# A change to a kernel

A Trainium2 kernel in raw Bass for eight cores. Each change is traced through the code before it is run; then its result is given, and at the end why.

## The inputs

From the reference program:

~~~python
kernel_name = 'mk_adj_resnorm_d4_adj_r2_98d504'
~~~

The reference program's inputs, by name, type and shape, before any split over the cores:

~~~text
x: float32 [2048, 512]
adj: float32 [2048, 2048]
L1_gnn_rel_pair_index: int32 [10000, 2]
L1_gnn_Wq: float32 [512, 512]
L1_gnn_bq: float32 [512]
L1_gnn_Wk: float32 [512, 512]
L1_gnn_bk: float32 [512]
L2_gnn_adj_scaling_factor: float32 []
L2_gnn_weight: float32 [512, 512]
L2_gnn_wgt_alpha: float32 []
L2_gnn_act_alpha: float32 []
L2_gnn_act_alpha2: float32 []
L3_gnn_W_q: float32 [512, 512]
L3_gnn_b_q: float32 [512]
L3_gnn_W_k: float32 [512, 512]
L3_gnn_b_k: float32 [512]
L3_gnn_W_v: float32 [512, 512]
L3_gnn_b_v: float32 [512]
~~~

## The kernel

This version passes the check below. Parts that the changes do not touch are left out, as marked.

~~~python
from contextlib import ExitStack
import numpy as np
import concourse.bass as bass
import concourse.mybir as mybir
FP32 = mybir.dt.float32
FP16 = mybir.dt.float16
INT32 = mybir.dt.int32
ALU = mybir.AluOpType
ACT = mybir.ActivationFunctionType
AX = mybir.AxisListType
CORES = 8
P = 128
N = 2048
D = 512
T = N // P
OWN = T // CORES
K4 = D // P
HALF = N // 2
HT = HALF // P
# ... lines 20 to 30 left out
MAGIC = 12582912.0
ACT_STEPS = 15.0
# ... lines 33 to 49 left out
CHECKS_SECOND = [(n,) for n in range(4, 14)] + [(14, 15)]
WEIGHTS_AT = (12, 12, 14, 14)
WEIGHT_PARTS = ((0, 0), (0, 1), (1, 0), (1, 1))
VERDICT_AT = 4
CHOICE_AT = 11
Q_AT = 2
T_AT = 3
SCORES_AT = (5, 6)
def ds(i, n):
    return bass.ds(i, n)
def wait_apart(eng, semaphore, n, waited):
    eng.wait_ge(semaphore, n)
    eng.sem_inc(waited, 1)
def convolve(pe, mem, m, b, tiles):
    for k in tiles:
        for h in range(2):
            w = mem.big[:, ds(m, 1), (h * T + k) * P:(h * T + k + 1) * P].rearrange("p a b -> p (a b)")
            last = pe.matmul(mem.psum[:, b, :], w, mem.sup[:, k, :], start=(k == 0 and h == 0),
                             stop=(k == T - 1 and h == 1), skip_group_check=True)
    return last
def load_weights(eng, mem, a):
    for v, n in zip(mem.raw, ("W_q", "W_k", "W_vT")):
        eng.dma_start(v, a[n].rearrange("(k p) d -> p k d", p=P)).then_inc(mem.sem("weights_in"), 16)
def weights_high(act, mem, loaded):
    act.wait_ge(mem.sem("weights_in"), loaded)
    for v, pair in zip(mem.raw, mem.weight_pairs):
        act.activation(pair[:, 0], v, ACT.Copy, scale=S64).then_inc(mem.sem("weights_high"), 1)
def weights_low(dve, mem, pairs_before):
    for i, (v, pair) in enumerate(zip(mem.raw, mem.weight_pairs)):
        dve.wait_ge(mem.sem("weights_high"), pairs_before + i + 1)
        high, low = (pair[:, h].rearrange("p a b -> p (a b)") for h in range(2))
        dve.scalar_tensor_tensor(low, v.rearrange("p a b -> p (a b)"), S64, high, ALU.mult, ALU.subtract)\
            .then_inc(mem.sem("weights_low"), 1)
class Memory:
    def __init__(self, nc, ctx):
        self.nc, self.ctx, self.sems = nc, ctx, {}
        self.big = ctx.enter_context(nc.sbuf_tensor("big", [P, T, 4096], FP16))
        self.arena = ctx.enter_context(nc.sbuf_tensor("arena", [P, ARENA // 4], FP32))
        self.psum = ctx.enter_context(nc.psum_tensor("psum", [P, 8, 512], FP32))
# ... lines 89 to 95 stand in the diff
        self.at = 0
        self.minus_half = self.col()
        self.f_out = self.col()
        self.relation_cols = self.col(13)
        self.at_first = self.at
    def sem(self, name):
        if name not in self.sems:
            self.sems[name] = self.nc.alloc_semaphore(name=name)
        return self.sems[name]
    def clear_sems(self):
        self.nc.clear_and_free_semaphores(list(self.sems.values()))
        self.nc.all_engine_barrier()
# ... lines 108 to 114 stand in the diff
        assert at % 4 == 0 and at + size <= ARENA, (at, size)
        v = self.arena[:, at // 4:(at + size) // 4]
        if dt != FP32:
            v = v.bitcast(dt)
        if len(dims) > 1:
            n = "abcd"[:len(dims)]
            v = v.rearrange(f"p ({' '.join(n)}) -> p {' '.join(n)}", **dict(zip(n, dims)))
        return v
    def bank16(self, b, n=8):
        nb = n // 8
        return self.psum[:, b:b + nb, :].rearrange("p a b -> p (a b)").bitcast(FP16)\
            .rearrange("p (a b) -> p a b", a=n)
def structured(nc, mem, a, x2_dram, rows_dram, out, flag, out_stored, CT, CHUNKS):
    mem.at = mem.at_first
    SLOTS_CHOSEN = (CT - OWN) * P
    OTHERS = T - OWN
    CHUNK = CT * P // CHUNKS
    CJ = CHUNK // P
    scores_at = SCORES_AT[:CHUNKS - 1]
    psum, ident, carve, col = mem.psum, mem.ident, mem.carve, mem.col
    def S(name):
        return mem.sem(f"slots{CT}_{name}")
    flat = mem.big[:].rearrange("p a b -> p (a b)")
    B = flat[:, 0:T * N].rearrange("p (k n) -> p k n", n=N)
    pair_a = flat[:, T * N:T * N + 2 * T * D].rearrange("p (k h d) -> p k h d", h=2, d=D)
    pair_b = flat[:, T * N + 2 * T * D:T * N + 4 * T * D].rearrange("p (k h d) -> p k h d", h=2, d=D)
    v1, v2, v3 = pair_a, pair_b, pair_a
    unread = [pair_b[:, 4 * b:4 * b + 4].rearrange("p k h d -> p (k h d)").bitcast(FP32) for b in range(2)]
    part_sum = [pair_b[:, 8 + n].rearrange("p h d -> p (h d)").bitcast(FP32) for n in range(len(FILLERS))]
    fillers = {job[0][0]: (n, job[-1][2]) for n, job in enumerate(FILLERS)}
    qT = [pair_a[:, T - 2 + b, 0, :].rearrange("p (k c) -> p k c", c=P) for b in range(2)]
    x = carve(0, [T, D], FP32)
    x3 = carve(0, [T, 2, D], FP16)
    stage = [carve(32768 + 8192 * s, [N], FP32) for s in range(SLOTS)]
    wraw = pair_b[:, T - K4:T].rearrange("p k h d -> p (k h d)").bitcast(FP32).rearrange("p (k d) -> p k d", d=D)
    hbuf = [carve(57344 + 2048 * b, [D], FP32) for b in range(2)]
    qbuf, sbuf = carve(61440, [D], FP32), carve(63488, [D], FP32)
    r_row = carve(65536, [N], FP32)
    wq8 = carve(73728, [K4, D], FP16)
    ident_f, r_turned = carve(73728, [P], FP32), carve(74240, [P], FP32)[0:T, :]
    q16 = [carve(77824 + 1024 * b, [D], FP16) for b in range(2)]
# ... lines 156 to 161 left out
    far, place, fits = (carve(69792 + 64 * i, [OTHERS], FP32) for i in range(3))
    d_left, node_ids = carve(69984, [T], FP32), carve(70048, [T], FP32).bitcast(INT32)
    ones = carve(72704, [P], FP16)
    node_of = carve(72960, [CT - OWN], FP32).bitcast(INT32)
    d_sel, d_turned = carve(73056, [CT], FP32), carve(73120, [P], FP32)[0:CT, :]
    d_row = carve(CT * D * 4, [CT * P], FP32)
    gathered = carve((T - K4) * D * 4, [N], FP32)
    wq, wk = carve(32768, [2, K4, D], FP16), carve(40960, [2, K4, D], FP16)
    raw3 = carve(49152, [K4, D], FP32)
    q_pair, t_pair = carve(49152, [2, K4, OWN * P], FP16), carve(53248, [2, K4, OWN * P], FP16)
    rows = [carve(57344 + 4 * CT * P * i, [CT * P], FP32) for i in range(OWN)]
    h3buf = [carve(74752 + 2048 * b, [D], FP32) for b in range(2)]
    smask = [carve(at, [CHUNK], FP16) for at in (78848, 70656, 71680)]
    after = pair_b.rearrange("p k h d -> p (k h d)")
    xT = after[:, 0:2 * K4 * CT * P].rearrange("p (c n) -> p c n", n=CT * P)
    free = 2 * K4 * CT * P
    bT = [after[:, free + N * b:free + N * (b + 1)].rearrange("p (k c) -> p k c", c=P) for b in range(2)]
    b_slots = [after[:, free + 2 * N:free + 3 * N], carve(66560, [N], FP16)]
    free += 3 * N
    tmp = [after[:, free + 2 * OWN * P * b:free + 2 * OWN * P * (b + 1)].bitcast(FP32) for b in range(2)]
    def late(at, dims, dt):
        size = int(np.prod(dims)) * (1 if dt == FP16 else 2)
        assert at // 2 + size <= T * N
        v = flat[:, at // 2:at // 2 + size]
        v = v.bitcast(FP32) if dt == FP32 else v
        n = "abc"[:len(dims)]
        return v.rearrange(f"p ({' '.join(n)}) -> p {' '.join(n)}", **dict(zip(n, dims))) if len(dims) > 1 else v
    p_pair = [late(4 * CT * P * i, [2, CT * P], FP16) for i in range(OWN)]
    pT = [late(4 * CT * P * (OWN + i), [2, CT, P], FP16) for i in range(OWN)]
    wv_raw, wv = late(18432, [K4, D], FP32), late(26624, [2, K4, D], FP16)
    bv_raw, bv = late(34816, [D], FP32)[0:1, :], late(49152, [2, D], FP16)[0:1]
    att = [late(36864 + 2048 * i, [D], FP32) for i in range(OWN)]
    att_pair = [late(40960 + 2048 * i, [2, D], FP16) for i in range(OWN)]
    attT = [late(45056 + 2048 * i, [2 * K4, P], FP16) for i in range(OWN)]
    a_diag, r, d64, y_scale, e, dz = (col(T) for _ in range(6))
    row_sum, count, beta, miss, f_col = (col(T) for _ in range(5))
    alpha, newton, asym, lone = e, f_col, dz, a_diag
    deg = col()
# ... lines 200 to 205 stand in the diff
    b_q, b_k, b_k_pair = (row_sum[:, 0:K4], row_sum[:, K4:2 * K4],
                          row_sum[:, 2 * K4:3 * K4].bitcast(FP16).rearrange("p (h k) -> p h k", h=2))
    f_sel, fits_all = r[:, 0:CT], e[:, 0:1]
    ci, tops = y_scale[:, 0:2], e[:, 1:1 + CHUNKS * OWN]
    top_early, bias_early, bias_last, top = (dz[:, OWN * i:OWN * (i + 1)] for i in range(4))
    below, weight = dz[:, 4 * OWN:6 * OWN], dz[:, 6 * OWN:8 * OWN]
    totals = beta[:, 0:CHUNKS * OWN]
    total, part_total, inv, early_scale, last_scale = (a_diag[:, OWN * i:OWN * (i + 1)] for i in range(5))
    good_rows, top_good = wstats[:, T + 1:T + 2], wstats[:, T + 2:T + 4]
    def landed(n):
        return 16 * sum(2 if i < T else 1 for i in range(n % SLOTS, n + 1, SLOTS))
    CHECK = T
    LOADS = CHECK + 2 * T
    def turned_slot(i):
        return stage[(CHECK + 2 * i) % SLOTS][:, i * P:N]
    def plain_slot(i):
        return stage[(CHECK + 2 * i + 1) % SLOTS][:, i * P:N]
    def slot_free(n):
        if n < T:
            return [("row_sum", n + 1), ("B_made", n + 1)]
        i, plain = divmod(n - CHECK, 2)
        return [("miss" if plain else "asym", i + 1)]
    SECOND, THIRD = HT, HT + T
    FIRST_BANKS = (0, 1, 2, 4, 5, 6, 7, 0)
    def bank(s):
        if s < 0:
            return RESIDENT
        if s < SECOND:
            return FIRST_BANKS[s]
        return s % 3 if s < THIRD else (s - THIRD) % 2
    def bank_free(s):
        if s >= THIRD:
            m = s - THIRD
            return ("h_made", T - 1 + m) if m < 2 else ("h3_made", m - 1)
        if s < 0:
            return "part_sum", len(FILLERS)
        if s < SECOND + 3:
            users = [b for b in range(HT)] + [bank(n) for n in range(SECOND)]
# ... lines 244 to 250 left out
    EARLY = OWN * (CHUNKS - 1)
# ... lines 252 to 256 left out
    with nc.Block() as block:
# ... lines 258 to 306 left out
        @block.gpsimd
        def _(pool):
            jump_ahead(pool)
            step = [0]
            def chained(ins):
                step[0] += 1
                ins.then_inc(S("pool_chain"), 1)
                pool.wait_ge(S("pool_chain"), step[0])
            pool.memset(mem.minus_half, -0.5).then_inc(S("setup"), 1)
            pool.memset(ident[:], 0.0).then_inc(S("setup"), 1)
            pool.memset(mem.mean_matrix[:], 1.0 / P).then_inc(S("setup"), 1)
            pool.wait_ge(S("setup"), 3)
            pool.affine_select(out=ident[:], in_=ident[:], compare_op=ALU.not_equal, fill=1.0, base=0,
                               pattern=[[-1, P]], channel_multiplier=1).then_inc(S("setup"), 1)
            pool.wait_ge(S("diag_in"), 16)
            chained(pool.tensor_scalar(a_diag, a_diag, 1e-12, None, ALU.max))
            chained(pool.tensor_tensor(r, a_diag, mem.minus_half.to_broadcast([P, T]), ALU.pow))
            chained(pool.tensor_tensor(newton, r, r, ALU.mult))
            chained(pool.tensor_tensor(newton, newton, a_diag, ALU.mult))
            chained(pool.tensor_scalar(newton, newton, -0.5, 1.5, ALU.mult, ALU.add))
            pool.tensor_tensor(r, r, newton, ALU.mult).then_inc(S("r_made"), 1)
            pool.wait_ge(S("r_made"), 1)
            chained(pool.tensor_tensor(d64, a_diag, r, ALU.mult))
            chained(pool.tensor_scalar(y_scale, d64, 1.0 / S64, None, ALU.mult))
            pool.tensor_scalar(d64, d64, S64, None, ALU.mult).then_inc(S("d_made"), 1)
            pool.wait_ge(S("d_made"), 1)
            for k in range(T):
                c = slice(k, k + 1)
                pool.wait_ge(S("row_sum"), k + 1)
                chained(pool.tensor_scalar(deg, row_sum[:, c], 1.0, None, ALU.add))
                chained(pool.tensor_tensor(e[:, c], deg, mem.minus_half, ALU.pow))
                pool.tensor_tensor(dz[:, c], e[:, c], d64[:, c], ALU.mult).then_inc(S("dz"), 1)
                pool.wait_ge(S("dz"), k + 1)
            chained(pool.tensor_tensor(beta, e, r, ALU.mult))
            chained(pool.tensor_tensor(alpha, a_diag, e, ALU.mult))
            chained(pool.tensor_tensor(lone, row_sum, a_diag, ALU.subtract))
            pool.tensor_scalar(beta, beta, S64, None, ALU.mult).then_inc(S("u_scales"), 1)
            pool.wait_ge(S("w_var"), 1)
            pool.tensor_tensor(wtmp[2], wvar, mem.minus_half, ALU.pow).then_inc(S("w_rstd"), 1)
# ... lines 346 to 353 stand in the diff
                        .then_inc(S("choice_setup"), 1)
                    pool.memset(ones, 1.0).then_inc(S("choice_setup"), 1)
                    pool.iota(node_ids, pattern=[[P, T]], base=0, channel_multiplier=1).then_inc(S("choice_setup"), 1)
                    pool.memset(lower, 1.0).then_inc(S("choice_setup"), 1)
                    pool.wait_ge(S("choice_setup"), 4)
                    pool.affine_select(out=lower, in_=lower, compare_op=ALU.is_gt, fill=0.0, base=0,
                                       pattern=[[1, P]], channel_multiplier=-1).then_inc(S("choice_setup"), 1)
            def gather(t):
                if t >= CT:
                    return
                if t > OWN:
                    pool.wait_ge(S("b_slots"), t - OWN)
                pool.indirect_dma_start(gathered, None, a["adjT"],
                                        bass.IndirectOffsetOnAxis(ap=node_of[:, t - OWN:t - OWN + 1], axis=0))\
                    .then_inc(S("gathered"), 16)
            def x2_again(t):
                if t >= CT:
                    return
                pool.indirect_dma_start(x[:, t, :], None, x2_dram,
                                        bass.IndirectOffsetOnAxis(ap=node_of[:, t - OWN:t - OWN + 1], axis=0))\
                    .then_inc(S(f"x2_in{t}"), 16)
            pool.wait_ge(S("node_of"), 1)
            pool.wait_ge(S("h_made"), T)
            gather(OWN)
            gather(OWN + 1)
            for b in range(2):
                pool.wait_ge(S(f"x2_stored{b}"), 16 * (T // 2))
            x2_again(OWN)
            for m in range(CT + OWN):
                pool.wait_ge(S("aggr"), T + m + 1)
                chained(pool.tensor_scalar(ve, mv[:, 1:2], EPS if m < CT else S64 * S64 * EPS, None, ALU.add))
                pool.tensor_tensor(g, ve, mem.minus_half, ALU.pow).then_inc(S("rstd"), 1)
                pool.wait_ge(S("rstd"), T + m + 1)
                gather(m + OWN + 2)
                x2_again(m + OWN + 1)
        @block.scalar
        def _(act):
            jump_ahead(act)
            def summed(k):
# ... lines 393 to 395 left out
                act.activation(unread[k % 2], stage[k % SLOTS], ACT.Copy, accum_out=row_sum[:, k:k + 1])\
                    .then_inc(S("row_sum"), 1)
            def v1_high(k):
                act.wait_ge(S("dz"), k + 1)
                act.activation(v1[:, k, 0, :], x[:, k, :], ACT.Copy, scale=dz[:, k:k + 1]).then_inc(S("v1_high"), 1)
            def v2_high(i):
                act.wait_ge(S("w_made"), i + 1)
                if i == T - K4:
                    act.wait_ge(S("wq8"), 1)
                act.activation(v2[:, i, 0, :], hbuf[i % 2], ACT.Copy, scale=alpha[:, i:i + 1])\
                    .then_inc(S("v2_high"), 1)
            def squared(i):
                part = plain_slot(i)
                act.wait_ge(S("rho"), i + 1)
                act.activation(part, part, ACT.Square, bias=mem.minus_half).then_inc(S("squared"), 1)
                act.wait_ge(S("squared"), i + 1)
                act.activation(part, part, ACT.Square, bias=minus_quarter, accum_out=miss[:, i:i + 1])\
                    .then_inc(S("miss"), 1)
            act.wait_ge(S("setup"), 4)
            act.activation(quarter, mem.minus_half, ACT.Square).then_inc(S("quarter"), 1)
            act.wait_ge(S("quarter"), 1)
            act.activation(minus_quarter, quarter, ACT.Copy, scale=-1.0).then_inc(S("quarter"), 1)
            for k in range(T):
                summed(k)
                v1_high(k)
            act.wait_ge(S("quarter"), 2)
            for i in range(T):
                v2_high(i)
                if i - 1 in CHECKS_FIRST:
                    squared(CHECKS_FIRST[i - 1])
            def qT_out(m):
                act.wait_ge(S("qT_psum"), m + 1)
                if m >= 2:
                    act.wait_ge(S("sup_psum"), m - 1)
                act.activation(qT[m % 2], mem.bank16(4 + m % 2)[:, 0:K4, :], ACT.Copy).then_inc(S("qT_made"), 1)
            def support(m):
                act.wait_ge(S("sup_psum"), m + 1)
                if m >= 1:
                    act.wait_ge(S("v3_low"), m)
                act.activation(sbuf, psum[:, 6 + m % 2, :], ACT.Relu, scale=c_sup).then_inc(S("s_a"), 1)
            def v3_high(m):
                act.wait_ge(S("s_c"), m + 1)
                act.activation(v3[:, m, 0, :], sbuf, ACT.Copy, scale=d64[:, m:m + 1]).then_inc(S("v3_high"), 1)
            def weight_high(n, half):
# ... lines 440 to 452 stand in the diff
                if m >= 2:
                    support(m - 2)
                if 0 < m <= len(CHECKS_SECOND):
                    for n in CHECKS_SECOND[m - 1]:
                        squared(n)
                if m >= 2:
                    v3_high(m - 2)
                for part, at in zip(WEIGHT_PARTS, WEIGHTS_AT):
                    if m == at:
# ... lines 462 to 467 stand in the diff
            support(T - 1)
            v3_high(T - 1)
            def turned(t, n):
                if t >= CT:
                    return
                number = (t - OWN) * ROUNDS + n
                act.wait_ge(S("bT_psum"), number + 1)
                if n == 0 and t >= OWN + 2:
                    act.wait_ge(S("p3_done"), t - 1)
                    act.wait_ge(S("rows_made"), OWN * (t - 1))
                part = slice(T // ROUNDS * n, T // ROUNDS * (n + 1))
                act.activation(bT[t % 2][:, part, :], mem.bank16(6 + n), ACT.Copy).then_inc(S("b_turned"), 1)
            def x3_high(m):
                act.wait_ge(S("x3_made"), m + 1)
                act.activation(x3[:, m, 0, :], h3buf[m % 2], ACT.Copy).then_inc(S("x3_high"), 1)
            def xT_out(m):
                act.wait_ge(S("xT_psum"), m + 1)
                act.activation(xT[:, :, m * P:(m + 1) * P], mem.bank16(3), ACT.Copy).then_inc(S("xT_made"), 1)
            def high_of(pair, made, high, n):
                act.wait_ge(S(made), n + 1)
                act.activation(pair[:, 0, n, :], tmp[n % 2], ACT.Copy).then_inc(S(high), 1)
            for n in range(ROUNDS):
                turned(OWN, n)
            def numerators(n):
                i, c = UNITS[n]
                part = rows[i][:, c * CHUNK:(c + 1) * CHUNK]
                act.wait_ge(S("bias"), i + 1 if n < EARLY else OWN + i + 1)
                bias = (bias_early if n < EARLY else bias_last)[:, i:i + 1]
                act.activation(part, part, ACT.Exp, bias=bias, scale=1.0 / ZS,
                               accum_out=totals[:, CHUNKS * i + c:CHUNKS * i + c + 1]).then_inc(S("exp"), 1)
                act.wait_ge(S("exp"), n + 1)
                act.activation(p_pair[i][:, 0, c * CHUNK:(c + 1) * CHUNK], part, ACT.Copy).then_inc(S("p_high"), 1)
            x3_high(0)
            for m in range(OWN, CT):
                if m > OWN:
                    x3_high(m - 1)
                if m == Q_AT + 1:
                    for n in range(K4):
# ... lines 506 to 520 left out
                if m == CT - 1:
                    act.wait_ge(S("wv_in"), 16)
                    act.activation(wv[:, 0], wv_raw, ACT.Copy, scale=S64).then_inc(S("wv_high"), 1)
                    act.wait_ge(S("bv_in"), 16)
                    act.activation(bv[:, 0, :], bv_raw, ACT.Copy, scale=S64).then_inc(S("bv_high"), 1)
# ... lines 526 to 530 left out
            act.activation(weight, below, ACT.Exp, scale=1.0 / ZS).then_inc(S("weight"), 1)
            def attended_early(i):
                act.wait_ge(S("pv_early"), i + 1)
                act.wait_ge(S("scales"), 1)
                act.activation(att[i], psum[:, 6 + i, :], ACT.Copy, scale=early_scale[:, i:i + 1])\
                    .then_inc(S("att_early"), 1)
            def att_high(i):
                act.wait_ge(S("att"), i + 1)
                act.activation(att_pair[i][:, 0, :], att[i], ACT.Copy).then_inc(S("att_high"), 1)
            def attT_out(i, h):
                n = 2 * i + h
                act.wait_ge(S("attT_psum"), n + 1)
                act.activation(attT[i][:, K4 * h:K4 * (h + 1), :], mem.bank16(attT_bank[n])[:, 0:K4, :], ACT.Copy)\
# ... lines 544 to 551 left out
        def _(dve):
            jump_ahead(dve)
            step = [0]
            def chained(ins):
                step[0] += 1
                ins.then_inc(S("dve_chain"), 1)
                dve.wait_ge(S("dve_chain"), step[0])
# ... lines 559 to 571 left out
            def first_out(i):
                w = hbuf[i % 2]
# ... lines 574 to 584 left out
            def v2_low(i):
                dve.wait_ge(S("v2_high"), i + 1)
                dve.scalar_tensor_tensor(v2[:, i, 1, :], hbuf[i % 2], alpha[:, i:i + 1], v2[:, i, 0, :],
# ... lines 588 to 602 left out
            def weight_steps():
# ... lines 604 to 611 left out
                dve.tensor_scalar(wq8, wraw, MAGIC, MAGIC, ALU.add, ALU.subtract).then_inc(S("wq8"), 1)
            def constants():
                dve.wait_ge(S("scalars_in"), 16)
                chained(dve.reciprocal(r_act, act_alpha))
                chained(dve.tensor_scalar(r_steps, r_act, ACT_STEPS, None, ALU.mult))
                chained(dve.reciprocal(wtmp[1], act_alpha2))
                chained(dve.tensor_scalar(wtmp[0], act_alpha, 1.0 / ACT_STEPS, 1.0 / WGT_STEPS, ALU.mult, ALU.mult))
# ... lines 619 to 623 left out
                chained(dve.tensor_scalar(mem.f_out, wtmp[2], 1.0 / (ACT_STEPS * S64 * S64), None, ALU.mult))
# ... lines 625 to 638 left out
            dve.wait_ge(S("setup"), 4)
            dve.tensor_copy(ident_f, ident[:]).then_inc(S("ident_f"), 1)
            b_rows(0)
            dve.wait_ge(S("r_psum"), 1)
            dve.tensor_copy(r_turned, psum[0:T, HT - 1, 0:P]).then_inc(S("r_turned"), 1)
            v1_low(0)
            for k in range(1, T):
                b_rows(k)
                v1_low(k)
                if k == 2:
                    constants()
                for n, job in enumerate(FILLERS):
                    if job[-1][3] == k - 1:
                        part_out(n)
            dve.wait_ge(S("u_scales"), 1)
            first_out(0)
            for i in range(1, HT):
                first_out(i)
                v2_low(i - 1)
            v2_low(HT - 1)
            out_scales()
            weight_mean()
            for i in range(HT, T):
                first_out(i)
                if i == HT + 4:
                    weight_steps()
                v2_low(i)
                if i == HT + 2:
                    weight_deviation()
                if i in CHECKS_FIRST:
                    symmetric(CHECKS_FIRST[i])
                    scaled(CHECKS_FIRST[i])
            def moments(buf, made, n):
                dve.wait_ge(S(made), n + 1)
                chained(dve.bn_stats(stats, buf))
                dve.bn_aggr(mv, stats).then_inc(S("aggr"), 1)
            def summed_up(m):
                h = hbuf[m % 2]
# ... lines 677 to 695 stand in the diff
                dve.tensor_scalar(sbuf, sbuf, MAGIC, MAGIC, ALU.add, ALU.subtract).then_inc(S("s_c"), 1)
            def v3_low(m):
                dve.wait_ge(S("v3_high"), m + 1)
                dve.scalar_tensor_tensor(v3[:, m, 1, :], sbuf, d64[:, m:m + 1], v3[:, m, 0, :], ALU.mult,
                                         ALU.subtract).then_inc(S("v3_low"), 1)
            def d_in_parts():
                dve.wait_ge(S("choice_setup"), 5)
                chained(dve.tensor_copy(slot_numbers, iota))
                dve.tensor_copy(ident_f2, ident[:]).then_inc(S("ident_f"), 1)
                chained(dve.tensor_copy(d_parts[:, :, 0], d64))
                chained(dve.tensor_tensor(d_left, d64, d_parts[:, :, 0], ALU.subtract))
                chained(dve.tensor_copy(d_parts[:, :, 1], d_left))
                chained(dve.tensor_tensor(d_left, d_left, d_parts[:, :, 1], ALU.subtract))
                chained(dve.tensor_copy(d_parts[:, :, 2], d_left))
                dve.tensor_copy(d_parts[:, :, 3], node_ids).then_inc(S("d_parts"), 1)
            def nearness():
                dve.wait_ge(S("neighbours"), 1)
                found = psum[:, 3, 0:OTHERS]
                chained(dve.tensor_scalar(far, found, 0.5, FAR, ALU.is_lt, ALU.mult))
                dve.tensor_scalar(near, found, 0.5, None, ALU.is_gt).then_inc(S("near"), 1)
            def placed():
                dve.wait_ge(S("places"), 1)
                chained(dve.tensor_tensor(place, psum[:, 3, 0:OTHERS], far, ALU.add))
                chained(dve.tensor_scalar(fits, place, SLOTS_CHOSEN - 0.5, None, ALU.is_lt))
                chained(dve.tensor_scalar(far, place, FAR - 0.5, None, ALU.is_gt))
                chained(dve.tensor_tensor(fits, fits, far, ALU.max))
                chained(dve.tensor_reduce(fits_all, fits, axis=AX.X, op=ALU.min))
            def choice(b):
                if b:
                    dve.wait_ge(S("d_slots"), b)
                for n in range(BATCH * b, min(BATCH * (b + 1), OTHERS)):
                    end = min(SLOTS_CHOSEN, P * (n + 1))
                    last = dve.tensor_scalar(one_hot[n % BATCH][:, 0:end], slot_numbers[:, 0:end], place[:, n:n + 1],
                                             None, ALU.is_equal)
                last.then_inc(S("one_hot"), 1)
            def slot_scales():
                dve.wait_ge(S("d_slots"), BATCHES)
                d_slots = psum[:, 3, 0:4 * (CT - OWN)].rearrange("p (t q) -> p t q", q=4)
# ... lines 734 to 777 left out
            for m in range(T):
# ... lines 779 to 784 left out
                quantised(m)
# ... lines 786 to 818 left out
            def x3_made(m):
# ... lines 820 to 838 left out
                dve.wait_ge(S("rstd"), T + m + 1)
                dve.tensor_scalar(h, h, mv[:, 0:1], g, ALU.subtract, ALU.mult).then_inc(S("x3_made"), 1)
# ... lines 841 to 877 left out
            def scored(c, i):
# ... lines 879 to 884 left out
                dve.tensor_tensor_reduce(out=part, in0=part, in1=smask[c // (CHUNKS - 1) * (i + 1)], scale=1.0,
# ... lines 886 to 888 left out
            def bias_of(bias, largest):
                dve.tensor_scalar(bias, largest, -1.0 / ZS, float(np.log(PSCALE)), ALU.mult, ALU.add)\
                    .then_inc(S("bias"), 1)
# ... lines 892 to 978 left out
            def finished(i):
# ... lines 980 to 986 left out
                dve.bn_aggr(mv, stats).then_inc(S("aggr"), 1)
                dve.wait_ge(S("rstd"), T + CT + i + 1)
                dve.tensor_scalar(att[i], att[i], mv[:, 0:1], g, ALU.subtract, ALU.mult).then_inc(S("out_made"), 1)
# ... lines 990 to 1003 left out
        def _(pe):
# ... lines 1005 to 1059 left out
            def turn_q(m):
                pe.wait_ge(S("q16"), m + 1)
                if m >= 2:
                    pe.wait_ge(S("qT_made"), m - 1)
                for k in range(K4):
                    last = pe.transpose(mem.bank16(4 + m % 2)[:, k, :], q16[m % 2][:, k * P:(k + 1) * P], ident[:])
                last.then_inc(S("qT_psum"), 1)
# ... lines 1067 to 1210 left out
            def turn_p(n):
# ... lines 1212 to 1215 left out
                elif n == 1:
# ... lines 1217 to 1314 left out
def propagation(nc, mem, a, x1_dram):
    big, psum, ident, S, carve = mem.big, mem.psum, mem.ident, mem.sem, mem.carve
# ... lines 1317 to 1326 left out
    hbuf = carve(57344, [D], FP32)
    x1buf = [carve(69632 + 2048 * b, [D], FP32) for b in range(2)]
    col = mem.col
    sum_m, sum_a, sum_t = col(T), col(T), col(T)
    dz, dm = col(T), col(T)
    deg = [col() for _ in range(4)]
    stats, mv, rs1 = col(6), col(2), col()
    wstats, wmv, wmean, wvar, wscale, wtmp = col(24), col(2), col(), col(), col(), [col() for _ in range(4)]
    r_act, c_sup = col(), col()
    sums_scale, diagonal = col(), col()
# ... lines 1337 to 1346 left out
    with nc.Block() as block:
# ... lines 1348 to 1392 left out
        def _(pool):
            pool.memset(ident[:], 0.0).then_inc(S("setup"), 1)
            pool.memset(mem.mean_matrix[:], 1.0 / P).then_inc(S("setup"), 1)
            pool.memset(mem.minus_half, -0.5).then_inc(S("setup"), 1)
# ... lines 1397 to 1401 left out
            def degree(k, b):
# ... lines 1403 to 1417 left out
                pool.tensor_tensor(deg[2], deg[0], mem.minus_half, ALU.pow).then_inc(S("deg_e"), 1)
# ... lines 1419 to 1426 left out
            pool.tensor_tensor(wtmp[2], wvar, mem.minus_half, ALU.pow).then_inc(S("w_rstd"), 1)
            for m in range(0, T):
                wait_apart(pool, S("aggr1"), m + 1, S("waited_pool"))
                pool.tensor_scalar(deg[0], mv[:, 1:2], EPS, None, ALU.add).then_inc(S("ve1"), 1)
                pool.wait_ge(S("ve1"), m + 1)
                pool.tensor_tensor(rs1, deg[0], mem.minus_half, ALU.pow).then_inc(S("rstd1"), 1)
        @block.scalar
        def _(act):
            def m_high(k, b, src, n):
                act.wait_ge(S("m_sum"), n)
                act.wait_ge(S("m_free"), n)
                act.activation(mpair[b][:, 0, :], src[:, 0, :], ACT.Copy, scale=S64).then_inc(S("m_high"), 1)
            def z_high(k, b, n, xn):
                act.wait_ge(S(f"x_in{b}"), xn)
                act.wait_ge(S("m_free"), n)
                act.activation(zpair[b][:, 0, :], xbuf[b], ACT.Copy, scale=dz[:, ds(k, 1)]).then_inc(S("z_high"), 1)
            def rows_first(k, b4):
                c, b = ds(k, 1), b4 % 2
                act.wait_ge(S(f"rows_in{b}"), (k - b) * 16 + 32)
                act.activation(rows[b][:, 1, :], rows[b][:, 1, :], ACT.Copy, scale=SUMS, accum_out=sum_t[:, c])
                act.activation(rows[b][:, 0, :], rows[b][:, 0, :], ACT.Copy, scale=SUMS,
                               accum_out=sum_a[:, c]).then_inc(S("sums_at"), 1)
                act.wait_ge(S(f"rows0_in{b4}"), (k - b4) * 8 + 32)
                act.activation(regions(0, 0, k), blocks(rows0[b4][:, 1, :]), ACT.Copy, scale=S64).then_inc(S("t_high"), 1)
# ... lines 1451 to 1461 left out
            def u_high(half):
                def one(j):
# ... lines 1464 to 1467 left out
                    act.activation(u[:, 0, HT * half + j, :], psum[:, j, :], ACT.Copy,
                                   scale=dm[:, HT * half + j:HT * half + j + 1]).then_inc(S("u_high"), 1)
# ... lines 1470 to 1472 left out
            def t_high(k, b4):
                act.wait_ge(S(rows2_in[b4]), rows2_count(k, b4))
                act.activation(regions(0, 1, k), blocks(rows2[b4][:, 1, :]), ACT.Copy, scale=S64).then_inc(S("t_high"), 1)
# ... lines 1476 to 1492 left out
        def _(dve):
# ... lines 1494 to 1499 left out
            def chained(ins):
                step[0] += 1
                ins.then_inc(S("w_chain"), 1)
                dve.wait_ge(S("w_chain"), step[0])
            act_alpha, wgt_alpha, act_alpha2, adj_scale = (mem.scal[:, i:i + 1] for i in range(4))
            def quantise_weight():
# ... lines 1506 to 1524 left out
                chained(dve.tensor_scalar(wraw, wraw, WGT_STEPS, MAGIC, ALU.mult, ALU.add))
                dve.tensor_scalar(wq8, wraw, MAGIC, None, ALU.subtract).then_inc(S("wq8"), 1)
                dve.wait_ge(S("wq8"), 1)
            def constants():
                chained(dve.reciprocal(r_act, act_alpha))
                chained(dve.reciprocal(wtmp[1], act_alpha2))
                chained(dve.tensor_scalar(wtmp[0], act_alpha, 1.0 / ACT_STEPS, 1.0 / WGT_STEPS, ALU.mult, ALU.mult))
# ... lines 1532 to 1536 left out
                chained(dve.tensor_scalar(mem.f_out, wtmp[2], 1.0 / (ACT_STEPS * S64), None, ALU.mult))
# ... lines 1538 to 1627 left out
            def normed(m, b):
# ... lines 1629 to 1631 left out
                dve.scalar_tensor_tensor(hbuf, psum[:, b, :], 1.0 / (S64 * S64), xbuf[b], ALU.mult,
# ... lines 1633 to 1636 left out
                dve.bn_stats(stats, hbuf).then_inc(S("stats1"), 1)
                wait_apart(dve, S("stats1"), n, S("waited_dve"))
                dve.bn_aggr(mv, stats).then_inc(S("aggr1"), 1)
                dve.wait_ge(S("rstd1"), n)
                dve.wait_ge(S(f"x1_kept{b}"), (m - b) * 8 + 16)
                dve.tensor_scalar(x1buf[b], hbuf, mv[:, 0:1], rs1, ALU.subtract, ALU.mult).then_inc(S("x1_made"), 1)
# ... lines 1643 to 1696 left out
def relation_attention(nc, mem, a, x1_dram, x2_dram, r_act, c_sup):
    big, psum, ident, S, carve = mem.big, mem.psum, mem.ident, mem.sem, mem.carve
# ... lines 1699 to 1714 left out
    hbuf, qbuf = carve(49152, [D], FP32), carve(51200, [D], FP32)
# ... lines 1716 to 1720 left out
    top, total, inv, stats, mv, ve, rstd = (mem.relation_cols[:, i:j] for i, j in
# ... lines 1722 to 1728 left out
    with nc.Block() as block:
# ... lines 1730 to 1762 left out
        def _(pool):
            for i in range(0, T):
                wait_apart(pool, S("turn"), at(i, AFTER + 6), S("waited_pool"))
                pool.tensor_scalar(ve, mv[:, 1:2], EPS, None, ALU.add).then_inc(S("turn"), 1)
                pool.wait_ge(S("turn"), at(i, AFTER + 7))
                pool.tensor_tensor(rstd, ve, mem.minus_half, ALU.pow).then_inc(S("turn"), 1)
        @block.scalar
        def _(act):
            act.wait_ge(S("turn"), 5)
            for k in range(K4):
                for b in range(2):
                    act.wait_ge(S("relation_x1T"), 2 * k + b + 1)
                    last = act.activation(x1T[:, k, HALF * b:HALF * (b + 1)],
                                          psum[:, 2 * b:2 * b + 2, :].rearrange("p a b -> p (a b)"), ACT.Copy)
# ... lines 1777 to 1779 left out
            for i in range(0, T):
                for h in range(HEADS):
                    act.wait_ge(S("turn"), at(i, HEAD + 9 * h + 5))
                    act.activation(score, score, ACT.Exp, bias=top, accum_out=total).then_inc(S("turn"), 1)
                act.wait_ge(S("turn"), at(i, AFTER + 1))
                act.activation(sharesT.rearrange("p a b -> p (a b)"),
                               psum[:, 4:8, :].rearrange("p a b -> p (a b)"), ACT.Copy).then_inc(S("turn"), 1)
                act.wait_ge(S("turn"), at(i, AFTER + 15))
                act.activation(qT, mem.bank16(2), ACT.Copy).then_inc(S("turn"), 1)
            for k in range(0, T):
                act.wait_ge(S("turn"), k * 3 + (END + 1))
                act.activation(big[:, :, ds(k * P, P)], rows.rearrange("p (a b) -> p a b", b=P), ACT.Copy,
                               scale=S64).then_inc(S("turn"), 1)
            weights_high(act, mem, 48)
        @block.vector
        def _(dve):
# ... lines 1796 to 1811 left out
            for i in range(0, T):
# ... lines 1813 to 1834 left out
                for h in range(HEADS):
# ... lines 1836 to 1848 left out
                    dve.tensor_scalar(ve, inv, 1.0 / HEADS, None, ALU.mult).then_inc(S("turn"), 1)
                    dve.wait_ge(S("turn"), at(i, first + 8))
                    if h == 0:
                        dve.tensor_scalar(shares, score, ve, None, ALU.mult).then_inc(S("turn"), 1)
                    else:
                        dve.scalar_tensor_tensor(shares, score, ve, shares, ALU.mult, ALU.add).then_inc(S("turn"), 1)
                dve.wait_ge(S("turn"), at(i, AFTER + 3))
                dve.tensor_tensor(hbuf, psum[:, 0, :], x1[:, ds(i, 1), :].rearrange("p a b -> p (a b)"), ALU.add)\
                    .then_inc(S("turn"), 1)
                dve.wait_ge(S("turn"), at(i, AFTER + 4))
                dve.bn_stats(stats, hbuf).then_inc(S("turn"), 1)
                wait_apart(dve, S("turn"), at(i, AFTER + 5), S("waited_dve"))
                dve.bn_aggr(mv, stats).then_inc(S("turn"), 1)
                dve.wait_ge(S("turn"), at(i, AFTER + 8))
                dve.tensor_scalar(x2buf, hbuf, mv[:, 0:1], rstd, ALU.subtract, ALU.mult).then_inc(S("turn"), 1)
                dve.wait_ge(S("turn"), at(i, AFTER + 10))
                dve.tensor_scalar(qbuf, x2buf, r_act, 1.0, ALU.mult, ALU.min).then_inc(S("turn"), 1)
                dve.wait_ge(S("turn"), at(i, AFTER + 11))
                dve.tensor_scalar(qbuf, qbuf, ACT_STEPS, MAGIC, ALU.mult, ALU.add).then_inc(S("turn"), 1)
                dve.wait_ge(S("turn"), at(i, AFTER + 12))
                dve.tensor_scalar(qpair[:, 0, :], qbuf, MAGIC, None, ALU.subtract).then_inc(S("turn"), 1)
                dve.wait_ge(S("turn"), at(i, AFTER + 13))
                dve.scalar_tensor_tensor(qpair[:, 1, :], qbuf, MAGIC, qpair[:, 0, :], ALU.subtract, ALU.subtract)\
# ... lines 1872 to 1875 left out
                dve.tensor_scalar(sbuf, sbuf, 1.0, ACT_STEPS, ALU.min, ALU.mult).then_inc(S("turn"), 1)
                dve.wait_ge(S("turn"), at(i, AFTER + 19))
                dve.tensor_scalar(sup[:, ds(i, 1), :].rearrange("p a b -> p (a b)"), sbuf, MAGIC, MAGIC, ALU.add,
# ... lines 1879 to 1945 left out
def attention(nc, mem, a, x2_dram, out):
    big, psum, ident, S, carve = mem.big, mem.psum, mem.ident, mem.sem, mem.carve
# ... lines 1948 to 1954 left out
    hbuf = carve(69632, [D], FP32)
    x3pair = [carve(71680, [2, D], FP16), carve(75776, [2, D], FP16)]
    v_sum = carve(73728, [D], FP32)
    t_sum = [v_sum, hbuf]
# ... lines 1959 to 1965 left out
    mem.at = 15
    col = mem.col
    biases = col(2 * K4)
    bias_high, bias_low = (col(K4).bitcast(FP16) for _ in range(2))
    gk, c0, tmpc = col(K4), col(), col(K4)
    ci, ci_part = col(T), col(T)
    biases64 = col(2 * K4)
    bqk_sum = col()
    stats, mv, ve, rstd = col(6), col(2), col(), col()
    top, bias, total, inv = col(2), col(2), col(2), col(2)
# ... lines 1976 to 1983 left out
    with nc.Block() as block:
# ... lines 1985 to 2006 left out
        def _(pool):
            def inverse_deviation(n, made, ve_sem, rstd_sem):
                wait_apart(pool, S(made), n, S("waited_pool"))
                pool.tensor_scalar(ve, mv[:, 1:2], EPS, None, ALU.add).then_inc(S(ve_sem), 1)
                pool.wait_ge(S(ve_sem), n)
                pool.tensor_tensor(rstd, ve, mem.minus_half, ALU.pow).then_inc(S(rstd_sem), 1)
# ... lines 2013 to 2017 left out
        def _(act):
            def x_side(m, b):
                act.wait_ge(S("x3_made"), m + 1)
                act.wait_ge(S("xT_psum"), m + 1)
                act.activation(x3pair[b][:, 0, :], x3[:, ds(m, 1), :].rearrange("p a b -> p (a b)"),
                               ACT.Copy).then_inc(S("x3_high"), 1)
            x_side(0, 0)
            x_side(1, 1)
            for k in range(K4):
                act.wait_ge(S("g_psum"), k + 1)
                act.activation(g[:, 0, k, :], psum[:, 4 + k, :], ACT.Copy, scale=1.0 / S64).then_inc(S("g_high"), 1)
            act.wait_ge(S("small_psum"), 1)
            act.activation(wv[:, 0, :, :], wvt, ACT.Copy, scale=S64).then_inc(S("wv_high"), 1)
            def v_high(m):
                act.wait_ge(S("v_sum"), m + 1)
                act.activation(value(ds(m, 1), 0), v_sum, ACT.Copy, scale=S64).then_inc(S("v_high"), 1)
            def xT_out(m):
                act.wait_ge(S("xT_psum"), m + 3)
                act.activation(big[:, ds(m, 1), 0:1024].rearrange("p a (k c) -> p (a k) c", c=P),
                               mem.bank16(2), ACT.Copy).then_inc(S("xT_made"), 1)
# ... lines 2038 to 2042 left out
            def turned_out(c):
                for e in range(K4):
                    act.wait_ge(S("t_sum"), c * K4 + e + 1)
                    act.activation(tT(slice(4 * c, 4 * c + 4), 0, e),
                                   t_sum[e % 2].rearrange("p (a b) -> p a b", b=P), ACT.Copy).then_inc(S("t_high4"), 1)
# ... lines 2048 to 2052 left out
            def numerators(i, b, parts=1):
                act.wait_ge(S("bias"), i + 1)
                act.activation(rows[b], rows[b], ACT.Exp, bias=bias[:, b:b + 1], scale=1.0 / ZS,
# ... lines 2056 to 2058 left out
                for h in range(parts):
                    half = slice(h * N // parts, (h + 1) * N // parts)
                    act.activation(ppair[b][:, 0, half], rows[b][:, half], ACT.Copy).then_inc(S("p_high"), 1)
            def evacuate(i, b):
                for q in range(2):
# ... lines 2064 to 2066 left out
                    act.activation(pT(b, 0, slice(8 * q, 8 * q + 8)), mem.bank16(4 + q), ACT.Copy)\
                        .then_inc(S("pT_high"), 1)
            def weighted(i, b):
                act.wait_ge(S("pv"), i + 3)
                act.wait_ge(S("inv"), i + 1)
                act.activation(attended[b], psum[:, 7, :], ACT.Relu, scale=inv[:, b:b + 1]).then_inc(S("relu"), 1)
# ... lines 2073 to 2079 left out
        def _(dve):
# ... lines 2081 to 2086 left out
            def convolved(m, b):
# ... lines 2088 to 2091 left out
                dve.scalar_tensor_tensor(hbuf, psum[:, b, :], mem.f_out, x2in[b], ALU.mult, ALU.add)\
# ... lines 2093 to 2096 left out
                dve.bn_stats(stats, hbuf).then_inc(S("stats3"), 1)
                wait_apart(dve, S("stats3"), n, S("waited_dve"))
                dve.bn_aggr(mv, stats).then_inc(S("aggr3"), 1)
                dve.wait_ge(S("rstd3"), n)
                dve.tensor_scalar(xm, hbuf, mv[:, 0:1], rstd, ALU.subtract, ALU.mult).then_inc(S("x3_made"), 1)
# ... lines 2102 to 2177 left out
            def maximum(i, b):
# ... lines 2179 to 2181 left out
                dve.tensor_tensor_reduce(out=rows[b], in0=rows[b], in1=mask, scale=1.0, scalar=-3.0e38,
                                         op0=ALU.add, op1=ALU.max, accum_out=top[:, b:b + 1]).then_inc(S("top"), 1)
                dve.wait_ge(S("top"), i + 1)
                dve.tensor_scalar(bias[:, b:b + 1], top[:, b:b + 1], -1.0 / ZS, float(np.log(PSCALE)), ALU.mult,
                                  ALU.add).then_inc(S("bias"), 1)
# ... lines 2187 to 2204 left out
            def finished(i, b):
# ... lines 2206 to 2212 left out
                dve.bn_aggr(mv, stats).then_inc(S("aggr4"), 1)
                dve.wait_ge(S("rstd4"), n)
                dve.tensor_scalar(xi, attended[b], mv[:, 0:1], rstd, ALU.subtract, ALU.mult).then_inc(S("out_made"), 1)
# ... lines 2216 to 2226 left out
        def _(pe):
# ... lines 2228 to 2283 left out
            def turn_x(c):
                for e in range(K4):
                    if c:
                        pe.wait_ge(S("t_sum"), (c - 1) * K4 + e + 1)
                    elif e == 2:
# ... lines 2289 to 2300 left out
            def scores(i, first=False):
                for c in range(4):
# ... lines 2303 to 2305 left out
                    elif c % 2 == 0:
# ... lines 2307 to 2352 left out
    mem.at = mem.at_first
# ... lines 2354 to 2359 left out
def gnn_stack(nc, a, out):
    with ExitStack() as ctx:
        mem = Memory(nc, ctx)
# ... lines 2363 to 2366 left out
        flag = ctx.enter_context(nc.sbuf_tensor("flag", [1, 1], INT32))
# ... lines 2368 to 2425 left out
~~~

## The check

Each version is built for the chip and then run in the instruction-level simulator with its race detector on. The run must end, and the outputs must be finite and agree with the reference within bounds. A version can fail by a data race, a semaphore race, a deadlock, NaN or inf, wrong values, a read of memory that it has not written, or a refusal by the build. The simulator fills memory that was never written with NaN and refuses most reads of bytes that still belong to an earlier tile.

## Change 1, to the kernel above

~~~diff
--- before.py
+++ after.py
@@ -89,7 +89,7 @@
         self.ident = ctx.enter_context(nc.sbuf_tensor("ident", [P, P], FP16))
         self.mean_matrix = ctx.enter_context(nc.sbuf_tensor("mean_matrix", [P, P], FP32))
         self.scal = ctx.enter_context(nc.sbuf_tensor("scal", [P, 4], FP32))
-        self.small = ctx.enter_context(nc.sbuf_tensor("small", [P, 260], FP32))
+        self.small = ctx.enter_context(nc.sbuf_tensor("small", [P, 264], FP32))
         self.sup = self.carve(32768, [T, D], FP16)
         self.raw = [self.carve(8192 * i, [K4, D], FP32) for i in range(3)]
         self.weight_pairs = [self.carve(at, [2, K4, D], FP16) for at in (57344, 24576)]
@@ -108,7 +108,7 @@
         self.sems = {}
     def col(self, n=1):
         self.at += n
-        assert self.at <= 260
+        assert self.at <= 264
         return self.small[:, self.at - n:self.at]
     def carve(self, at, dims, dt):
         size = int(np.prod(dims)) * (2 if dt == FP16 else 4)
@@ -200,6 +200,7 @@
     stats, mv, ve, g = col(6), col(2), col(), col()
     wstats, wmv, wmean, wvar, wscale, wtmp = col(24), col(2), col(), col(), col(), [col() for _ in range(4)]
     r_act, r_steps, c_sup = col(), col(), col()
+    g2, shift, g_steps = [col(), col()], [col(), col()], col()
     rho_sum = col(T)
     quarter, minus_quarter = col(), col()
     good, good_all = wstats[:, 0:T], wstats[:, T:T + 1]
@@ -346,8 +347,13 @@
             for m in range(T):
                 pool.wait_ge(S("aggr"), m + 1)
                 chained(pool.tensor_scalar(ve, mv[:, 1:2], 1.0 + EPS / 4.0, EPS * EPS / 4.0, ALU.mult, ALU.add))
-                pool.tensor_tensor(g, ve, mem.minus_half, ALU.pow).then_inc(S("rstd"), 1)
+                if m >= 2:
+                    pool.wait_ge(S("x2_made"), m - 1)
+                chained(pool.tensor_tensor(g2[m % 2], ve, mem.minus_half, ALU.pow))
+                pool.tensor_tensor(g_steps, g2[m % 2], r_steps, ALU.mult).then_inc(S("rstd"), 1)
+                pool.tensor_scalar(shift[m % 2], mv[:, 0:1], g2[m % 2], -1.0, ALU.mult, ALU.mult).then_inc(S("shift"), 1)
                 pool.wait_ge(S("rstd"), m + 1)
+                pool.wait_ge(S("shift"), m + 1)
                 if m == CHOICE_AT - 1:
                     pool.wait_ge(S("rho"), T)
                     pool.iota(iota, pattern=[[1, SLOTS_CHOSEN]], base=0, channel_multiplier=0)\
@@ -440,13 +446,24 @@
                 act.wait_ge(S("raw3_in"), 16 * (n + 1))
                 part = slice(2 * half, 2 * half + 2)
                 act.activation((wk, wq)[n][:, 0, part], raw3[:, part], ACT.Copy, scale=S64).then_inc(S("w3_high"), 1)
+            def quantised(m):
+                act.wait_ge(S("q_steps"), m + 1)
+                if m >= 2:
+                    act.wait_ge(S("qT_psum"), m - 1)
+                act.activation(q16[m % 2], qbuf, ACT.Copy, bias=-MAGIC).then_inc(S("q16"), 1)
             def x2_store(m):
+                x2 = x[:, m, :] if m < OWN else hbuf[m % 2]
+                act.wait_ge(S("shift"), m + 1)
+                act.wait_ge(S("q_wide"), m + 1)
+                act.activation(x2, hbuf[m % 2], ACT.Identity, bias=shift[m % 2], scale=g2[m % 2])\
+                    .then_inc(S("x2_made"), 1)
                 act.wait_ge(S("x2_made"), m + 1)
                 act.dma_start(x2_dram[m * P:(m + 1) * P, :], x[:, m, :] if m < OWN else hbuf[m % 2])\
                     .then_inc(S(f"x2_stored{m % 2}"), 16)
             act.wait_ge(S("constants"), 1)
             for m in range(T):
                 if m:
+                    quantised(m - 1)
                     x2_store(m - 1)
                 if m >= 2:
                     qT_out(m - 2)
@@ -462,6 +479,7 @@
                         weight_high(*part)
             qT_out(T - 2)
             support(T - 2)
+            quantised(T - 1)
             x2_store(T - 1)
             v3_high(T - 2)
             qT_out(T - 1)
@@ -677,19 +695,21 @@
                 dve.wait_ge(S("p2_done"), m + 1)
                 if m >= OWN + 2:
                     dve.wait_ge(S(f"x2_stored{m % 2}"), 16 * (m // 2))
+                elif m >= OWN:
+                    dve.wait_ge(S("x2_made"), m - 1)
                 dve.scalar_tensor_tensor(h, psum[:, bank(SECOND + m), :], y_scale[:, m:m + 1], x[:, m, :], ALU.mult,
                                          ALU.add).then_inc(S("h_made"), 1)
+                if m:
+                    dve.wait_ge(S("shift"), m)
                 moments(h, "h_made", m)
             def quantised(m):
-                x2 = x[:, m, :] if m < OWN else hbuf[m % 2]
                 dve.wait_ge(S("rstd"), m + 1)
-                dve.tensor_scalar(x2, hbuf[m % 2], mv[:, 0:1], g, ALU.subtract, ALU.mult)\
-                    .then_inc(S("x2_made"), 1)
-                dve.wait_ge(S("x2_made"), m + 1)
-                chained(dve.tensor_scalar(qbuf, x2, r_steps, ACT_STEPS, ALU.mult, ALU.min))
-                if m >= 2:
-                    dve.wait_ge(S("qT_psum"), m - 1)
-                dve.tensor_scalar(q16[m % 2], qbuf, MAGIC, MAGIC, ALU.add, ALU.subtract).then_inc(S("q16"), 1)
+                if m:
+                    dve.wait_ge(S("q16"), m)
+                dve.tensor_scalar(qbuf, hbuf[m % 2], mv[:, 0:1], g_steps, ALU.subtract, ALU.mult)\
+                    .then_inc(S("q_wide"), 1)
+                dve.wait_ge(S("q_wide"), m + 1)
+                dve.tensor_scalar(qbuf, qbuf, ACT_STEPS, MAGIC, ALU.min, ALU.add).then_inc(S("q_steps"), 1)
             def support(m):
                 dve.wait_ge(S("s_a"), m + 1)
                 chained(dve.tensor_scalar(sbuf, sbuf, 1.0, ACT_STEPS, ALU.min, ALU.mult))
~~~

### Trace

1. Hunks in order.
- `small` and the bound in `col` go from 260 to 264 columns, which is 16 bytes per partition.
- `structured` allocates `g2` (2 columns), `shift` (2) and `g_steps` (1).
- Pool now makes `g2[m % 2]`, `g_steps` and `shift[m % 2]`, with a new semaphore `shift` and a wait on `x2_made`.
- ACT gains `quantised(m)`, which writes `q16`, and takes over the x2 write inside `x2_store`.
- ACT's calls are placed in its loop and tail.
- DVE's `summed_up` gains waits on `x2_made` and `shift`.
- DVE's `quantised` becomes two passes over `qbuf`, with semaphores `q_wide` and `q_steps`, and loses its x2 and `q16` writes.

2. Space. `small` goes from 1040 to 1056 bytes. Can 16 bytes overflow SBUF? `big` takes 16·4096·2 = 131072. The highest printed carve is `smask` at 78848; its siblings at 70656 and 71680 suggest 1024 bytes each, so the arena reaches at least about 79872. `ident` is 256, `mean_matrix` 512, `scal` 16, `small` 1056, `flag` 4. The sum is 212788, against about 208 KiB. `ARENA` itself is left out, so the small margin is only an estimate, but nothing printed exceeds it. Five columns are added and the bound rises by four; that fits if at least one column was spare.

3. Operands. `act.activation(q16[m % 2], qbuf, ACT.Copy, bias=-MAGIC)` has an immediate bias; the Trainium skill's ScalarE page allows immediate scale and bias, with one single-rounding fp32 FMA. `qbuf` holds integer plus 12582912, so the subtraction is exact and the small integer fits fp16. `ACT.Identity` with `[P,1]` bias and scale is the page's per-partition form. Pool's `tensor_scalar` takes `mv[:, 0:1]`, a pointer `g2` and the constant -1.0, all in SBUF. DVE's `q_wide` takes two fp32 pointer scalars, `mv[:, 0:1]` and `g_steps`, of one dtype. These close.

4. Values. Before: min((h-mean)·g·r_steps, 15), rounded by adding and subtracting MAGIC. After: (h-mean)·(g2·r_steps), min with 15, add MAGIC, stored as fp32, then minus MAGIC. The rounding still happens when fp32 holds x+MAGIC. The new association can flip only a value within fp32 rounding of a half step. x2 = h·g2 - mean·g2 is the same function. This closes apart from rare one-step changes.

5. Pool, first trips. m=0: `aggr` 1, `ve` chained, `g2[0]` chained, then `g_steps` to `rstd` 1 and `shift[0]` to `shift` 1, both waited. m=2 rewrites `g2[0]` and `shift[0]`: it first waits `x2_made` ≥ 1, which is tile 0's Identity, their reader on ACT. m=15 waits 14, which covers tile 13. `r_steps` is written in DVE's chained `constants()` long before DVE's `aggr` increments, so it is defined and ordered.

6. `g_steps` is a single column. Can m+1 overwrite it while DVE reads it for m? DVE waits `q_wide` m+1 inside `quantised(m)`, and Pool's next write needs `aggr` m+2 from a later `bn_aggr`. That relies on `quantised(m)` preceding `moments` of m+1, which the single `mv` it reads already demands. It closes.

7. `mv` has a second late reader, Pool's `shift` instruction, after `rstd`'s increment. Before the next `bn_aggr`, `summed_up(m+1)` waits `shift` ≥ m+1. For the last tile, ACT's `x2_store(15)` waits `shift` 16 before `v3_high(14)` and `v3_high(15)`, and DVE's `v3_low(15)` waits `v3_high` 16, so later `moments` calls come after. It closes.

8. `hbuf`. Tile m is written by `summed_up(m)`, read by `q_wide`, then read by ACT and, for m ≥ 2, overwritten there; ACT waits `q_wide` m+1. Tiles 2 and 3 reuse buffers whose tiles 0 and 1 ACT reads: the waits are `x2_made` ≥ 1 and ≥ 2. Tile 4 waits `x2_stored0` ≥ 32, which means tiles 0 and 2 are stored, and each store follows `x2_made`. Tile 15 waits `x2_stored1` ≥ 112, covering tiles 1, 3, ..., 13. It closes. ACT waits for its own `x2_made` before `dma_start`, so the DMA sees completed data.

9. `qbuf` and `q16`. DVE waits `q16` ≥ m before rewriting `qbuf`, so ACT's read of m-1 is over. The second pass waits `q_wide`; ACT waits `q_steps`. `q16[m % 2]` is rewritten after `qT_psum` ≥ m-1, so PE has finished tile m-2. At m=15 that is 14. It closes.

10. Does the wait on `q16` make a cycle? DVE `quantised(m)` needs ACT `quantised(m-1)`, issued in ACT iteration m after iteration m-1 ends. That earlier iteration needs `sup_psum` for tile m-3, `s_c` for m-3 and the `rho` of `CHECKS_SECOND[m-2]`. At m=7: ACT iteration 6 does `support(4)`, `squared(9)`, `v3_high(4)`. DVE must have issued its support 4 and scaled 9 before `quantised(7)`. The neighbouring lines of DVE's loop are left out. ACT's numbering pairs support m-2 with iteration m, and the first-phase checks run one iteration earlier on DVE, so both would precede. No printed line shows a cycle here.

11. The tail is tighter: ACT runs `qT_out(T - 2)`, `support(T - 2)`, `quantised(T - 1)`. `support(14)` waits `sup_psum` 15, while PE's `turn_q(15)` waits `q16` 16, which now follows `support(14)` on ACT. If PE issued `turn_q(15)` before the support matmuls of 14, both would wait for ever. In the loop the order differs: `quantised(m-1)` comes before `support(m-2)`, so either PE order works there. PE's calls are left out. The tail's existing placement of `support(T - 2)` ahead of `x2_store(T - 1)` suggests that support 14 comes first on PE, but does not prove it. The question stays open, without a printed failure.

12. Semaphores. `x2_made`, `q16`, `q_steps`, `q_wide` and `shift` each have one incrementing queue in the printed code, and counts are m+1. The `rstd` totals are unchanged, so later waits at T+m+1 still match. `ACT.Identity` is listed as a function of the precision table's cheap class; it appears in every set, and the build places loads anyway.

13. Weighing. The riskiest new access is Pool's `shift` reading `mv` after `rstd`; `dve.wait_ge(S("shift"), m)` in `summed_up` closes it. Every printed reuse is guarded. The remaining risk is a deadlock at the tail through PE's unseen order, with a tight space total behind it. The forecast is a pass.

Verdict before the run: it passes the check (chance of passing: 69 in 100).

### Result

The version passed the check. It also gave the right result on a Trainium2 chip.

## Why change 1 passed

A near version failed with a data race:

~~~text
RaceCondition: Single-core race (core 0)
WRITE(arena) without proper synchronization with prior op READ(arena) which is Activation instruction #60, but this WRITE is only synchronized with Activation instructions through #59.
Prior Instruction I-755 : ACT Activation wait:S[slots8_q_wide]>=1 out=[dt.float32@arena_set:[[19968, 128], [1, 512]]] in=[dt.float32@arena_set+14336:[[19968, 128], [1, 512]], dt.float32@small_set+240:[[264, 128], [1, 1]], dt.float32@small_set+238:[[264, 128], [1, 1]], 0] func=ActivationFunctionType.Identity  update:S[slots8_x2_made]++1
[cut]
~~~

From that version to this one:

~~~diff
--- before.py
+++ after.py
@@ -696,4 +696,6 @@
                 if m >= OWN + 2:
                     dve.wait_ge(S(f"x2_stored{m % 2}"), 16 * (m // 2))
+                elif m >= OWN:
+                    dve.wait_ge(S("x2_made"), m - 1)
                 dve.scalar_tensor_tensor(h, psum[:, bank(SECOND + m), :], y_scale[:, m:m + 1], x[:, m, :], ALU.mult,
                                          ALU.add).then_inc(S("h_made"), 1)
~~~

The place most easily broken is the reuse of `hbuf` for m=2 and 3. `OWN` is 16 // 8 = 2. For tiles 0 and 1, ACT's `act.activation(x2, hbuf[m % 2], ACT.Identity, ...)` now reads `hbuf` and writes `x`. In the kernel before the change, DVE did this read and waited for `x2_made` before `qbuf`, so DVE itself protected its next write.

Now the reader is on another engine. The `x2_stored` wait starts only at `m >= OWN + 2`, that is 4. For tiles 2 and 3, `elif m >= OWN:` with `dve.wait_ge(S("x2_made"), m - 1)` waits for 1 and 2, the Identities of tiles 0 and 1.

The near version lacked those two lines. Its message names I-755, the tile 0 Identity: `slots8_q_wide` >= 1, input at `arena_set+14336` (57344 / 4, `hbuf[0]`). The message does not name the writer; likely it is the `h` write of `summed_up(2)`. Being synchronized only through Activation #59 fits a wait on `q16`, which ACT's `quantised(0)` raises just before the Identity. Pool's own `x2_made` wait cannot help: it follows `aggr` 3, after that write.

The rule comes from the message: a write must be ordered after a prior read on another engine.

The trace in hindsight. The forecast was right. Step 8 decided it: it ran tiles 2 and 3 and closed the `hbuf` reuse with `x2_made` ≥ 1 and ≥ 2, the guard the near version lacked. Step 13 ranked the `mv` read as the riskiest access, though the near version broke at the `hbuf` reuse that step 8 had closed. The pass settles three open doubts: the column total in step 2, the tail deadlock in step 11, and the loop cycle in step 10. Steps 6, 10 and 11 rested on left-out lines of the DVE and PE loops. Step 2 estimated the arena at 79872 bytes; the message's row of 19968 fp32 confirms it.

To carry over. When a read of a double buffer moves to another engine, check each trip's next write of that buffer, including the first trips that an existing wait skips because their result goes elsewhere.
